# A change to a kernel

A Trainium2 kernel in raw Bass. Each change is traced through the code before it is run; then its result is given, and at the end why.

## The inputs

The reference program's inputs, by name, type and shape:

~~~text
x: float32 [100000, 64]
src: int32 [25000]
dst: int32 [25000]
edge_attr_3: float32 [25000, 3]
edge_weight: float32 [25000]
L0_gnn_w_proj: float32 [4, 64, 64]
L0_gnn_radial_score: float32 [4, 64]
L0_gnn_tangential_score: float32 [4, 64]
L0_gnn_radial_distance_scale: float32 []
L0_gnn_w_out: float32 [64, 64]
L1_gnn_nb_W: float32 [3, 64, 64]
L1_gnn_nb_b: float32 [3, 64]
L1_gnn_self_W: float32 [3, 64, 64]
L1_gnn_self_b: float32 [3, 64]
L1_gnn_att1_W: float32 [3, 128, 64]
L1_gnn_att1_b: float32 [3, 64]
L1_gnn_att2_W: float32 [3, 64, 1]
L1_gnn_att2_b: float32 [3, 1]
~~~

## The kernel

This version passes the check below. Parts that the changes do not touch are left out, as marked.

~~~python
from contextlib import ExitStack
import numpy as np
import concourse.bass as bass
from concourse import mybir
F32 = mybir.dt.float32
BF16 = mybir.dt.bfloat16
I32 = mybir.dt.int32
ALU = mybir.AluOpType
ACT = mybir.ActivationFunctionType
AX = mybir.AxisListType
ds = bass.ds
P = 128
N, F = 100000, 64
E = 25000
HEADS, LAYERS = 4, 3
H8 = 2 * HEADS
GAMMA, ZETA = -0.45, 1.05
LN_EPS = 1e-5
TE = 126
CARRY = TE
T = 200
HT = T // 2
SLOTS = T * TE
# ... lines 24 to 31 stand in the diff
OFFSET = 1 << 23
# ... lines 33 to 35 left out
T1 = 196
SL1 = T1 * P
RB1 = SL1 // 256
NC1 = T1 // C
# ... lines 40 to 42 left out
HC = 8
KC = T // HC
SCAN = KC * TE
RW = 8
DCH = 96
DB = NCH
DA = DCH - DB
TAILP = (N - P * RW * DCH) // (2 * RW)
assert P * RW * DCH + 2 * RW * TAILP == N
def build(nc, a, out):
    ctx = ExitStack()
    with ctx:
        def sb(name, shape, dt=F32):
            return ctx.enter_context(nc.sbuf_tensor(name, shape, dt))
        def sem(name):
            return ctx.enter_context(nc.semaphore(name))
        def dram(name, shape, dt=F32):
            return nc.dram_tensor(name, shape, dt, kind="Internal").ap()
# ... lines 61 to 67 stand in the diff
        flag_d = dram("tile_flags", (2, 2, T))
        pos_d = dram("position_of", (N, 1))
        x1_d = dram("x_after_layer0", (N, F))
        xt_d = [dram(f"layer_rows{l}", (SL1, F)) for l in range(2)]
        base_d = dram("base_rows", (NC1, P, C * F))
# ... lines 73 to 85 stand in the diff
        dstat = sb("dstat", [P, 3, 3, RW])
        KA, KB = b1[:, 0:512], b1[:, 512:1024]
        NI = b1[:, 1024:1536].bitcast(I32)
# ... lines 89 to 96 stand in the diff
        TR = b1[0:HT, 4400:4400 + 512].bitcast(I32)
        D1 = b1[0:HT, 4920:4920 + 512].bitcast(I32)
# ... lines 99 to 116 left out
        SMB = b2[0:RB1, 4100:4228].bitcast(BF16)
        PIX = [b2[0:RB1, 4300 + k * RB1:4300 + (k + 1) * RB1] for k in range(2)]
# ... lines 119 to 146 stand in the diff
        STg = [den[:, 2048 + k * 512:2560 + k * 512].rearrange("p (t e) -> p t e", e=P) for k in range(2)]
        IDS = den[0:64, 0:SCAN + 2]
# ... lines 149 to 159 left out
        CT = den[0:HT, 1424:1680].rearrange("r (q f) -> r q f", f=F)
# ... lines 161 to 164 left out
        bBuf = [tuple(regs[:, 6400 + (3 * k + i) * 512:6400 + (3 * k + i + 1) * 512].rearrange("p (r f) -> p r f", f=F) for i in range(3))
# ... lines 166 to 187 left out
        link, linkR, full, A1, A2r = [sb(n_, [1, RB1]) for n_ in ("link", "linkR", "full", "both_full", "both_fullR")]
# ... lines 189 to 192 left out
        DCc = sb("DCc", [P, T1])
        far_c = sb("far_c", [P, T1])
        farf = sb("farf", [P, T1])
        steps = sb("steps", [P, 256])
        row_of = sb("row_of", [P, 1])
        perm_i = [perm0, VAL1[:, :].bitcast(I32)]
# ... lines 199 to 201 left out
        tiny_c = sb("tiny_c", [P, 1])
# ... lines 203 to 209 stand in the diff
        bias3 = sb("bias3", [P, LAYERS])
        rscale = sb("rscale", [P, 1])
        wT = b1[0:F, 11100:11100 + 512]
        ident = sb("ident", [P, P])
        eps_c = sb("eps_c", [P, 1])
        bank = [ctx.enter_context(nc.psum_tensor(f"bank{i}", [P, 512], F32)) for i in range(8)]
        s = {}
        def signal(name):
            if name not in s:
                s[name] = sem(name)
            return s[name]
        def pipelined(eng, stages, n=NCH):
# ... lines 222 to 235 left out
        def staged(n, stages):
            for i in range(n + max(lag for lag, _ in stages)):
                for lag, fn in stages:
                    if 0 <= i - lag < n:
                        fn(i - lag)
        def flat8(t_, b):
            return t_[:, b].rearrange("p c d f -> p (c d f)")
        def pair_major(t_):
            return t_[:, 0:T1].rearrange("p (c h q) -> p q h c", q=2, h=2)
# ... lines 245 to 248 left out
        def early(c):
            return isinstance(c, int) and c < 2
        def tiles(c, shift=0):
            return slice(c * C + shift, c * C + shift + C) if isinstance(c, int) else ds(c * C + shift, C)
        def one(c, k):
            return slice(c * C + k, c * C + k + 1) if isinstance(c, int) else ds(c * C + k, 1)
        def bc(ap, n):
            return ap.unsqueeze(len(ap.shape)).broadcast_to([*ap.shape, n])
        ctx.enter_context(nc.allow_non_contiguous_dma(reason="columns of flags, biases and ends of tiles"))
        block = ctx.enter_context(nc.Block())
        def dense_rows(ap, c):
            if isinstance(c, int):
                return ap[0:P * RW * DCH, :].rearrange("(p c r) f -> c p r f", c=DCH, r=RW)[c]
            return ap[0:P * RW * DCH, :].rearrange("(p c r) f -> c p r f", c=DCH, r=RW)[ds(c, 1)].rearrange("o p r f -> (o p) r f")
        def dense_tail(ap, u):
            return ap[P * RW * DCH:N, :].rearrange("(p u r) f -> u p r f", u=2, r=RW)[u]
        dBuf = list(zip(dX, dC, dQ))
        assert all(len(range(k, DA + 2, 3)) == (DA + 2) // 3 for k in range(3))
        RUN_A, RUN_B = ("da", 0, 0), ("da", DA + 2, (DA + 2) // 3)
        LOOP_A, LOOP_B = ("dl", 0, 0), ("dl", DB, DB // 2)
        def dense_stores(k):
            return len(range(k, DA + 2, 3))
        def dense_first(v, tag, c, k, n, j, buf):
            X_, C_, _ = buf[k]
            v.wait_ge(signal(f"{tag[0]}_in{k}"), (j + (tag[2] + 1)) * 16)
            v.tensor_reduce(dstat[0:n, k, 0], X_[0:n], AX.X, ALU.add)
            v.drain()
            v.scalar_tensor_tensor(C_[0:n], dstat[0:n, k, 0].unsqueeze(2).broadcast_to([n, RW, F]), -1.0 / F,
                                   X_[0:n], ALU.mult, ALU.add).then_inc(signal(f"{tag[0]}_cen"), 1)
        def dense_second(v, tag, c, k, n, buf):
            v.wait_ge(signal(f"{tag[0]}_sq"), c + (tag[1] + 1))
            v.tensor_reduce(dstat[0:n, k, 1], buf[k][2][0:n], AX.X, ALU.add).then_inc(signal(f"{tag[0]}_var"), 1)
        def dense_third(v, tag, c, k, n, buf):
            X_, C_, _ = buf[k]
            v.wait_ge(signal(f"{tag[0]}_std"), c + (tag[1] + 1))
            v.reciprocal(dstat[0:n, k, 2], dstat[0:n, k, 2])
            v.drain()
            v.scalar_tensor_tensor(C_[0:n], C_[0:n], 0.0,
                                   dstat[0:n, k, 2].unsqueeze(2).broadcast_to([n, RW, F]), ALU.max, ALU.mult)
            v.drain()
            v.tensor_tensor(X_[0:n], X_[0:n], C_[0:n], ALU.add).then_inc(signal(f"{tag[0]}_done"), 1)
# ... lines 290 to 292 left out
        def dense_root(s_, tag, c, k, n, buf):
            s_.wait_ge(signal(f"{tag[0]}_var"), c + (tag[1] + 1))
            s_.activation(dstat[0:n, k, 2], dstat[0:n, k, 1], ACT.Sqrt, bias=eps_c[0:n, :], scale=1.0 / F).then_inc(signal(f"{tag[0]}_std"), 1)
        def dense_sp(sp, tag, src, dst):
            t_ = tag
            def load(c, k, j):
                if j is not None:
                    sp.wait_ge(signal(f"{t_[0]}_out{k}"), (j + t_[2]) * 16)
                if isinstance(c, int) and c >= DA:
                    sp.dma_start(dX[k][0:TAILP], dense_tail(src, c - DA)).then_inc(signal(f"{t_[0]}_in{k}"), 16)
                else:
                    sp.dma_start(dX[k], dense_rows(src, c)).then_inc(signal(f"{t_[0]}_in{k}"), 16)
            def store(c, k):
                sp.wait_ge(signal(f"{t_[0]}_done"), c + (t_[1] + 1))
                if isinstance(c, int) and c >= DA:
                    sp.dma_start(dense_tail(dst, c - DA), dX[k][0:TAILP]).then_inc(signal(f"{t_[0]}_out{k}"), 16)
                else:
                    sp.dma_start(dense_rows(dst, c), dX[k]).then_inc(signal(f"{t_[0]}_out{k}"), 16)
# ... lines 311 to 323 left out
        def dense_dve(v, tag):
# ... lines 325 to 341 left out
        def dense_act(s_, tag):
            t_, parts = tag, lambda c: P if not isinstance(c, int) or c < DA else TAILP
            dense_square(s_, t_, 0, 0, P, dBuf)
            turns = (DA - 1) // 3
            with s_.Fori(0, turns) as j:
                for k in range(3):
                    dense_square(s_, t_, j * 3 + k + 1, (k + 1) % 3, P, dBuf)
                    dense_root(s_, t_, j * 3 + k, k, P, dBuf)
            for c in range(3 * turns, DA + 2):
# ... lines 351 to 403 stand in the diff
            def step(c, b, j):
                if not early(c):
                    sp.wait_ge(signal(f"{tag}_made{b}"), j)
                off = 128 + c * 512
                src = node_d[o:o + 1, off:off + 512] if isinstance(c, int) else node_d[o:o + 1, ds(off, 512)]
                sp.dma_start(NB[b].rearrange("p t e -> p (t e)"), src.broadcast_to([P, 512])).then_inc(signal(f"{tag}_ids{b}"), 16)
            pipelined(sp, [(0, step)])
        def build_S_dve(v, tag, o):
            def step(c, b, j):
                v.wait_ge(signal(f"{tag}_ids{b}"), (j + 1) * 16)
                v.tensor_tensor(S[:, tiles(c), :], NB[b], bc(node[o][:, tiles(c)], P), ALU.is_equal).then_inc(signal(f"{tag}_made{b}"), 1)
# ... lines 415 to 418 left out
        def carry_dve(v, tag, i=0):
# ... lines 420 to 432 left out
            v.tensor_copy(CT.rearrange("r q f -> r (q f)"), bank[0][0:HT, 0:256]).then_inc(signal(f"{tag}_carry"), 1)
        def carry_pe(pe, tag, i=0):
            pe.wait_ge(signal(f"{tag}_carry"), 2 * i + 1)
            for q in range(4):
                ins = pe.transpose(bank[0][0:HT, q * F:(q + 1) * F], CF[:, q // 2, (q % 2) * HT:(q % 2 + 1) * HT], ident[0:F, 0:F])
            ins.then_inc(signal(f"{tag}_carry_t"), 1)
# ... lines 439 to 448 stand in the diff
                             at(node_d, 128, [[KC * 128, HC], [128, KC], [1, TE]])).then_inc(signal("scan_ids"), 16)
                sp.dma_start(IDS[rows, 0:1], at(node_d, TE - 1, [[KC * 128, HC], [1, 1]])).then_inc(signal("scan_ids"), 16)
                sp.dma_start(IDS[rows, SCAN + 1:SCAN + 2], at(node_d, 128 + KC * 128, [[KC * 128, HC], [1, 1]])).then_inc(signal("scan_ids"), 16)
            for n_ in range(2):
                sp.wait_ge(signal("ends_up"), n_ + 1)
                sp.dma_start(crow[0:1, 0:320], ccol[0:64, 0:5]).then_inc(signal("ends_row"), 16)
                sp.wait_ge(signal("carry_row"), n_ + 1)
                sp.dma_start(ccol[0:64, 5:7], carr[0:1, 0:128]).then_inc(signal("carry_col"), 16)
            sp.dma_start(FLB[0][:, :, :], at(flag_d, 0, [[0, F], [1, 2 * T]])).then_inc(signal("flags"), 16)
# ... lines 458 to 460 left out
        def L0_pool(g, top):
            def step(c, b, j):
# ... lines 463 to 469 stand in the diff
                g.wait_ge(signal(f"n_out{b}"), 16 * C * (NCH // 2))
            g.sem_inc(signal("x1_fixed"), 1)
# ... lines 472 to 477 left out
        def row_carry(v, n_, is_max):
            R = crow[0:1, 0:320].rearrange("o (q k) -> o q k", k=5)
            last, frst, lp, ln_, full = [R[:, :, k] for k in range(5)]
# ... lines 481 to 504 left out
            v.tensor_tensor_scan(O[:, 0:m, 1][:, ::-1], A2_[:, 0:m][:, ::-1], B2_[:, 0:m][:, ::-1], first, op0, op1)
# ... lines 506 to 543 stand in the diff
            v.drain()
# ... lines 545 to 571 left out
            for q in range(4):
                n_ = min(8, KC - 8 * q)
# ... lines 574 to 599 left out
            def renew(c, b, j):
                v.wait_ge(signal("n_proj"), c + 1)
# ... lines 602 to 622 stand in the diff
                s_.wait_ge(signal("sm_t"), q + 1)
                s_.activation(SLk[:, 4 * q:4 * q + n_, :], bank[q % 2][0:64, 0:n_ * P].rearrange("q (k e) -> q k e", e=P)[:, :, 0:TE], ACT.Copy).then_inc(signal("sm_in"), 1)
# ... lines 625 to 638 left out
                    s_.sem_inc(signal("turn"), 1)
# ... lines 640 to 645 left out
        def ends_act(s_, tag, c, b, j, base=0):
            s_.wait_ge(signal(f"{tag}_fl"), c + (base + 1))
            s_.sem_inc(signal("turn"), 1)
            s_.activation(FLS[:, tiles(c), :], bank[6 + b][0:F, 0:2 * C].rearrange("f (c k) -> f c k", k=2), ACT.Copy).then_inc(signal(f"{tag}_fl_c"), 1)
        def ends_pe(pe, tag, ready, c, b, j, base=0, base2=0):
# ... lines 651 to 653 left out
            pe.sem_inc(signal("turn"), 1)
            for k in range(C):
# ... lines 656 to 673 stand in the diff
                    pe.wait_ge(signal("sm_in"), q - 1)
                ins = pe.transpose(bank[q % 2][0:64, (k % 4) * P:(k % 4 + 1) * P], LGP[:, k * 64:(k + 1) * 64], ident[:, :])
# ... lines 676 to 721 left out
        def order1_tiles_sp(sp):
            sp.wait_ge(signal("decoded1"), 1)
            sp.dma_start(at(same_d, 0, [[256, RB1], [1, 256]]), SMB).then_inc(signal("flags1"), 16)
# ... lines 725 to 731 stand in the diff
                if i >= RING:
                    g.wait_ge(landed, ring_need(use, i - RING))
                for u in range(C * c, C * c + C):
# ... lines 735 to 741 stand in the diff
        def half_need(b, l, i):
# ... lines 743 to 749 stand in the diff
                b = c % 2
# ... lines 751 to 757 stand in the diff
# ... lines 758 to 766 left out
            for c in range(NC1):
                b = c % 2
                g.wait_ge(signal("q2_fin"), c + 1)
                for k in range(C):
                    u = tile_of(c, k)
                    g.indirect_dma_start(out, bass.IndirectOffsetOnAxis(ap=scat_i[1][:, u:u + 1], axis=0), SUM[b][:, k, :], None,
                                         bounds_check=top, oob_is_err=False).then_inc(signal(f"f_out{b}"), 16)
# ... lines 774 to 817 left out
                def store(c, l=l):
                    sp.wait_ge(signal("q_out"), l * NC1 + c + 1)
                    sp.dma_start(sums_of(xt_d[l], c), TS[:, c % 2]).then_inc(signal(f"q_stored{c % 2}"), 16)
                def load(c):
                    b = c % 3
                    if c >= 3:
                        sp.wait_ge(signal("q2_fin"), c - 2)
                    sp.dma_start(LR[b][0].rearrange("p k f -> p (k f)"), base_d[c]).then_inc(signal(f"q2_ld{b}"), 16)
                    for n_ in range(2):
                        sp.dma_start(LR[b][1 + n_], sums_of(xt_d[n_], c)).then_inc(signal(f"q2_ld{b}"), 16)
# ... lines 828 to 831 left out
                    sp.sem_inc(signal("table"), 1)
# ... lines 833 to 836 left out
        def L1_dve(v):
# ... lines 838 to 864 left out
            for c in range(NC1):
                b = c % 2
# ... lines 867 to 873 stand in the diff
# ... lines 874 to 989 left out
        def L1_act(s_):
            dense_act(s_, RUN_B)
            for l in range(LAYERS):
                order = order_of(l)
# ... lines 994 to 1000 stand in the diff
                    if l == 0:
                        s_.activation(ownT[:, 256 * c:256 * c + 256], bank[b][:, 0:256], ACT.Copy)
                    s_.activation(FT[b], bank[b][:, 256:512], ACT.Copy).then_inc(signal("h_e1"), 1)
# ... lines 1004 to 1024 left out
                def rows(c, l=l):
# ... lines 1026 to 1032 left out
        def L1_pe(pe):
# ... lines 1034 to 1038 left out
            for l in range(LAYERS):
                order = order_of(l)
                def turn(i, l=l, order=order):
# ... lines 1042 to 1118 left out
                staged(NC1, [(0, bring), (2, turn_z), (3, turn_back)])
# ... lines 1120 to 1131 stand in the diff
                half = slice(r * F, (r + 1) * F)
# ... lines 1133 to 1137 left out
                sp.dma_start(bias2[half, :], a["L1_gnn_att1_b"].rearrange("l f -> f l"), allow_slow_non_contiguous=True).then_inc(wi, 16)
# ... lines 1139 to 1147 stand in the diff
            sp.wait_ge(signal("sorted"), 1)
            for o in range(2):
                sp.dma_start(key_d[o].rearrange("(p j) -> p j", p=P), KA[:, o * SW:(o + 1) * SW]).then_inc(signal("keys_out"), 16)
            sp.wait_ge(signal("keys_out"), 32)
            sp.dma_start(TR[:, 0:254].rearrange("r (h j) -> r h j", h=2).bitcast(F32),
                         at(key_d, 0, [[TE, HT], [HT * TE, 2], [1, 127]])).then_inc(signal("keys_back"), 16)
            sp.dma_start(TR[:, 254:512].bitcast(F32), at(key_d, SORT - 1, [[256, HT], [1, 258]])).then_inc(signal("keys_back"), 16)
            sp.wait_ge(signal("decoded"), 1)
            sp.dma_start(at(node_d, 128, [[128, HT], [HT * 128, 2], [1, 128]]), NTt[:, 0:2, :]).then_inc(signal("nodes_out"), 16)
            for k, t_ in enumerate((NLt, FUt)):
                sp.dma_start(at(flag_d, k * T, [[1, HT], [HT, 2]]), t_[:, 0:2], allow_slow_non_contiguous=True).then_inc(signal("nodes_out"), 16)
# ... lines 1159 to 1174 stand in the diff
            v.memset(A2[:, :], 0.0)
            v.memset(wo[:, :], 0.0)
# ... lines 1177 to 1187 stand in the diff
            v.drain()
# ... lines 1189 to 1298 left out
            v.tensor_tensor(SN[:, 255:256], SN[:, 255:256], N48, ALU.mult)
# ... lines 1300 to 1315 stand in the diff
            v.tensor_copy(link[:, :], flags[0])
# ... lines 1317 to 1325 left out
            v.memset(A2r[:, :], 0.0)
# ... lines 1327 to 1333 stand in the diff
        def _(s_):
# ... lines 1335 to 1343 stand in the diff
        def _(pe):
            pe.wait_ge(signal("iotas"), 1)
            pe.wait_ge(signal("weights_in"), 16 * 16)
# ... lines 1347 to 1353 left out
            for turn in range(1, 8):
                src = (KA, KB)[end_side[7 + turn - 1]]
# ... lines 1356 to 1359 left out
                src = (KA, KB)[mid_side[turn - 1]]
# ... lines 1361 to 1384 left out
        def _(g):
            top = g.to_reg(N - 1)
# ... lines 1387 to 1401 left out
# ... lines 1402 to 1449 stand in the diff
mid_side, end_side = [], []
# ... lines 1451 to 1469 left out
~~~

## The check

Each version is built for the chip and then run in the instruction-level simulator with its race detector on. The run must end, and the outputs must be finite and agree with the reference within bounds. A version can fail by a data race, a semaphore race, a deadlock, NaN or inf, wrong values, a read of memory that it has not written, or a refusal by the build. The simulator fills memory that was never written with NaN and refuses most reads of bytes that still belong to an earlier tile. The race detector takes semaphore waits and drains, with what follows from them, as order. Queue order serves between TensorE's matmuls and transposes, except in the row-tile case below; on another engine it does not order a compute instruction's write after an earlier compute instruction's read, whatever the distance. It also counts as data races, when nothing orders them, two engines on one PSUM bank and 32-partition quadrant, reads included; two matmuls from different row tiles of one tiling mode into one bank and quadrant; and two Pool instructions in which different Q7 cores both read or both write the same 16 partitions, the cores being counted from each operand's start partition. A wait on an engine's compute instruction covers its earlier compute instructions. Most reads of SBUF or PSUM bytes last written under another tensor's name are refused, padding included.

## Change 1, to the kernel above

~~~diff
--- before.py
+++ after.py
@@ -24,8 +24,13 @@
 C = 4
 NCH = T // C
 RING = 5
-SMALL = 20
-NSM = T // SMALL
+DEEP = 24
+ROWF = 2 * F + 1
+GRP = 5
+NG = T // GRP
+EP_ = 125
+PAIRS_IN = 2 * 16 * T // RING
+ROWS_IN = PAIRS_IN + 16 * T // RING
 SORT = 32768
 SW = SORT // P
 HALF = N // 2
@@ -61,7 +66,7 @@
         def at(ap, offset, pattern):
             return bass.AP(tensor=ap.tensor, offset=offset, ap=pattern)
         key_d = dram("keys", (2, SORT))
-        pay_d = dram("payload", (E, 2))
+        e_d = dram("edge_rows", (E, ROWF))
         dstf_d = dram("dst_float", (E, 1))
         NTROW = 128 + T * 128 + 128
         node_d = dram("tile_nodes", (2, NTROW))
@@ -73,13 +78,13 @@
         row_d = dram("row_of_far_degree", (1, SL1), BF16)
         same_d = dram("same_as_before", (1, SL1), BF16)
         cross_d = dram("one_run_across", (1, 1))
-        big1 = sb("big1", [P, T, F])
-        big2 = sb("big2", [P, T, F])
+        big = sb("big", [P, T, ROWF])
+        big1, big2 = big[:, :, 0:F], big[:, :, F + 1:ROWF]
         regs = sb("regs", [P, T * F])
         den = sb("den", [P, 9 * RW * F + 192])
         S = regs[:, :].bitcast(BF16).rearrange("p (t e) -> p t e", e=P)
-        b2 = big2[:, :, :].rearrange("p t f -> p (t f)")
-        b1 = big1[:, :, :].rearrange("p t f -> p (t f)")
+        flat_big = big[:, :, :].rearrange("p t f -> p (t f)")
+        b1, b2 = flat_big[:, 0:T * F], flat_big[:, T * F:2 * T * F]
         dX = [den[:, (3 * k) * 512:(3 * k + 1) * 512].rearrange("p (r f) -> p r f", f=F) for k in range(3)]
         dC = [den[:, (3 * k + 1) * 512:(3 * k + 2) * 512].rearrange("p (r f) -> p r f", f=F) for k in range(3)]
         dQ = [den[:, (3 * k + 2) * 512:(3 * k + 3) * 512].rearrange("p (r f) -> p r f", f=F) for k in range(3)]
@@ -89,8 +94,6 @@
         NF = b1[:, 1536:2048]
         EI = b1[:, 2048:2560].bitcast(I32)
         T1t, T2t = b1[:, 2560:3072], b1[:, 3072:3584]
-        EW = b1[:, 3584:3840]
-        PAYT = b1[:, 3840:4352].rearrange("p (j w) -> p j w", w=2)
         SG = b1[:, 4352:4368]
         PI = b1[:, 4368:4369].bitcast(I32)
         PB = b1[:, 4369:4376].bitcast(I32)
@@ -119,28 +122,29 @@
         PADT = b1[0:1, 9700:9828]
         INIT = b1[0:100, 10000:11000]
         node = [sb("node0", [P, T])]
-        scat_i = [sb(f"scat_i{o}", [P, n_], I32) for o, n_ in enumerate((T + 8, T1))]
-        own_i = [sb(f"own_i{o}", [P, n_], I32) for o, n_ in enumerate((T + 8, T1))]
-        far_i = [sb(f"far_i{o}", [P, n_], I32) for o, n_ in enumerate((T + 8, T1))]
+        scat_i = [sb(f"scat_i{o}", [P, n_], I32) for o, n_ in enumerate((T, T1))]
+        own_i = sb("own_i", [P, T1], I32)
+        far_i = sb("far_i", [P, T1], I32)
         pos_i = sb("pos_i", [P, T1], I32)
-        wneg = sb("wneg", [P, T])
-        perm0 = b2[:, 0:T].bitcast(I32)
-        payg = b2[:, 416:816].rearrange("p (t w) -> p t w", w=2)
+        perm0 = sb("perm0", [P, T], I32)
         posn = b2[:, 1416:1416 + T1].bitcast(I32)
         stepn = b2[:, 1700:1956].bitcast(I32)
-        small_v = sb("small_v", [P, 2, SMALL, 2])
-        small_i = sb("small_i", [P, 2, SMALL], I32)
         G = sb("G", [P, 2, C, 2, F])
         XC = sb("XC", [P, 2, C, 2, F])
         SQ = sb("SQ", [P, 2, C, 2, F])
         VS = sb("VS", [P, 2, C, F])
         TS = sb("TS", [P, 2, C, F])
         stat = sb("stat", [P, 2, 3, 2 * C])
-        idx_s = sb("idx_s", [P, 2, 2, C], I32)
+        idx_s = sb("idx_s", [P, 2, C], I32)
+        Gf = G[:, :, :, :, :].rearrange("p b c d f -> p (b c d f)")
+        by_e = [Gf[:, k * T:(k + 1) * T].bitcast(I32) for k in range(2)]
+        w_e = Gf[:, 2 * T:3 * T]
+        GR = regs[:, 0:DEEP * 8 * F].rearrange("p (r c d f) -> p r c d f", c=C, d=2, f=F)
+        ROW = b2[:, 6000:6000 + 2 * C * ROWF].rearrange("p (b c f) -> p b c f", b=2, f=ROWF)
+        DT = [regs[0:F + 1, k * GRP * P:(k + 1) * GRP * P] for k in range(2)]
         SE = sb("SE", [P, T, 2])
         Zs = [t_[:, :, :, :, :].rearrange("p b c d f -> p (b c d f)").rearrange("p (c h f) -> p c h f", c=C, f=F) for t_ in (G, XC)]
         ZTs = [SQ[:, :, :, :, :].rearrange("p b c d f -> p (b c d f)"), den[:, 1024:2048]]
-        LG = den[:, 3200:4800].rearrange("p (t h) -> p t h", h=H8)
         LGP = regs[:, 9480:9480 + T * H8]
         BT = den[:, 3200:4000].rearrange("p (t h) -> p t h", h=HEADS)
         NB = [den[:, k * 512:(k + 1) * 512].rearrange("p (t e) -> p t e", e=P) for k in range(2)]
@@ -203,7 +207,7 @@
         wp4 = sb("wp4", [P, HEADS, F])
         wm = sb("wm", [P, 2, F])
         rsT = sb("rsT", [F, H8])
-        A2 = sb("A2", [P, 2 * H8])
+        A2 = sb("A2", [P, H8])
         wo = sb("wo", [P, P])
         bias1 = sb("bias1", [P, 2, LAYERS])
         bias2 = sb("bias2", [P, LAYERS])
@@ -351,53 +355,49 @@
                 if c + 1 < DA + 2:
                     dense_square(s_, t_, c + 1, (c + 1) % 3, parts(c + 1), dBuf)
                 dense_root(s_, t_, c, c % 3, parts(c), dBuf)
-        def dense_in_loop_sp(sp, tag, src, dst, buf, others=()):
-            def load(c, b, j):
-                if not early(c):
-                    sp.wait_ge(signal(f"{tag[0]}_out{b}"), (j + tag[2]) * 16)
-                sp.dma_start(buf[b][0], dense_rows(src, c + DA)).then_inc(signal(f"{tag[0]}_in{b}"), 16)
-            def store(c, b, j):
-                sp.wait_ge(signal(f"{tag[0]}_done"), c + (tag[1] + 1))
-                sp.dma_start(dense_rows(dst, c + DA), buf[b][0]).then_inc(signal(f"{tag[0]}_out{b}"), 16)
-            pipelined(sp, [(0, load), (1, store), *others])
-        def gather_pair(g, top, tag, table):
-            def step(c, b, j):
-                g.wait_ge(signal(f"{tag}_free{b}"), j + 1)
-                g.sem_inc(signal("turn"), 1)
-                for k in range(C):
-                    for d in range(2):
-                        g.indirect_dma_start(G[:, b, k, d, :], None, table,
-                                             bass.IndirectOffsetOnAxis(ap=idx_s[:, b, d, k:k + 1], axis=0),
-                                             bounds_check=top, oob_is_err=False).then_inc(signal(f"{tag}_in{b}"), 16)
-            pipelined(g, [(0, step)])
-        def stage_indices(v, tag, idx, c, b):
-            for d, ix in enumerate(idx[:-1]):
-                v.tensor_copy(idx_s[:, b, d, :], ix[:, tiles(c)])
-            v.tensor_copy(idx_s[:, b, len(idx) - 1, :], idx[-1][:, tiles(c)]).then_inc(signal(f"{tag}_free{b}"), 1)
-        def norm_dve(v, tag, c, b, j, dtag, buf):
+        def pairs_sp(sp):
+            for c in range(NCH + 1):
+                if c < NCH:
+                    b = c % 2
+                    if c >= 2:
+                        sp.wait_ge(signal(f"dl_out{b}"), 16 * (c // 2))
+                    sp.dma_start(dBuf[b][0], dense_rows(a["x"], c + DA)).then_inc(signal(f"dl_in{b}"), 16)
+                if c:
+                    e, b = c - 1, (c - 1) % 2
+                    sp.wait_ge(signal("g_row"), e + 1)
+                    sp.dma_start(at(e_d, e * C * ROWF, [[T * ROWF, EP_], [1, C * ROWF]]),
+                                 ROW[0:EP_, b].rearrange("p c f -> p (c f)")).then_inc(signal(f"e_out{b}"), 16)
+                    sp.wait_ge(signal("dl_done"), e + 1)
+                    sp.dma_start(dense_rows(x1_d, e + DA), dBuf[b][0]).then_inc(signal(f"dl_out{b}"), 16)
+            for b in range(2):
+                sp.wait_ge(signal(f"dl_out{b}"), 16 * (NCH // 2))
+        def norm_dve(v, tag, c, b, dtag, buf, rows):
             flat = lambda t_: t_[:, b].rearrange("p c d f -> p (c d) f")
-            v.wait_ge(signal(f"{tag}_in{b}"), (j + 1) * (32 * C))
-            v.tensor_reduce(stat[:, b, 0], flat(G), AX.X, ALU.add)
-            v.drain()
-            v.scalar_tensor_tensor(flat(XC), bc(stat[:, b, 0], F), -1.0 / F, flat(G), ALU.mult, ALU.add).then_inc(signal(f"{tag}_cen"), 1)
-            if not (isinstance(c, int) and c == 0):
-                dense_third(v, dtag, c + (-1), 1 - b, P, buf)
+            v.tensor_reduce(stat[:, b, 0], rows, AX.X, ALU.add)
+            v.drain()
+            v.scalar_tensor_tensor(flat(XC), bc(stat[:, b, 0], F), -1.0 / F, rows, ALU.mult, ALU.add).then_inc(signal(f"{tag}_cen"), 1)
+            if c:
+                dense_third(v, dtag, c - 1, 1 - b, P, buf)
             v.wait_ge(signal(f"{tag}_sq"), c + 1)
             v.tensor_reduce(stat[:, b, 1], flat(SQ), AX.X, ALU.add).then_inc(signal(f"{tag}_var"), 1)
-            dense_first(v, dtag, c, b, P, j, buf)
+            dense_first(v, dtag, c, b, P, c // 2, buf)
             v.wait_ge(signal(f"{tag}_std"), c + 1)
             v.reciprocal(stat[:, b, 2], stat[:, b, 2])
             v.drain()
             v.scalar_tensor_tensor(flat(XC), flat(XC), 0.0, bc(stat[:, b, 2], F), ALU.max, ALU.mult)
             v.drain()
-        def norm_act(s_, tag, c, b, j, dtag, buf):
-            if not (isinstance(c, int) and c == 0):
-                dense_root(s_, dtag, c + (-1), 1 - b, P, buf)
+        def norm_act(s_, tag, c, b, dtag, buf):
+            if c:
+                dense_root(s_, dtag, c - 1, 1 - b, P, buf)
             s_.wait_ge(signal(f"{tag}_cen"), c + 1)
             s_.activation(SQ[:, b], XC[:, b], ACT.Square).then_inc(signal(f"{tag}_sq"), 1)
             s_.wait_ge(signal(f"{tag}_var"), c + 1)
             s_.activation(stat[:, b, 2], stat[:, b, 1], ACT.Sqrt, bias=eps_c[:, :], scale=1.0 / F).then_inc(signal(f"{tag}_std"), 1)
             dense_square(s_, dtag, c, b, P, buf)
+        def pair_need(c):
+            return (32 * C) * (c // RING + 1)
+        def rows_need(q):
+            return PAIRS_IN + (16 * GRP) * (q // RING + 1)
         def pairs(ap):
             return ap.rearrange("p c f -> p (c f)")
         def build_S_sp(sp, tag, o):
@@ -439,10 +439,8 @@
         def carry_sp(sp, tag, big, i=0):
             sp.wait_ge(signal(f"{tag}_carry"), 2 * i + 2)
             for q in range(4):
-                sp.dma_start(big[CARRY + q // 2:CARRY + q // 2 + 1, (q % 2) * HT:(q % 2 + 1) * HT, :].rearrange("o t f -> o (t f)"),
-                             CT[:, q, :]).then_inc(signal(f"{tag}_carried"), 16)
+                sp.dma_start(big[CARRY + q // 2:CARRY + q // 2 + 1, (q % 2) * HT:(q % 2 + 1) * HT, :], CT[:, q, :]).then_inc(signal(f"{tag}_carried"), 16)
         def L0_sp(sp):
-            sp.wait_ge(signal("sm_lg"), 1)
             for h in range(H8):
                 rows = slice(h * HC, (h + 1) * HC)
                 sp.dma_start(IDS[rows, 1:SCAN + 1].rearrange("c (k e) -> c k e", k=KC),
@@ -463,7 +461,7 @@
                 g.wait_ge(signal("n_rows"), c + 1)
                 g.sem_inc(signal("turn"), 1)
                 for k in range(C):
-                    g.indirect_dma_start(x1_d, bass.IndirectOffsetOnAxis(ap=idx_s[:, b, 0, k:k + 1], axis=0), G[:, b, k, 0, :], None,
+                    g.indirect_dma_start(x1_d, bass.IndirectOffsetOnAxis(ap=idx_s[:, b, k:k + 1], axis=0), G[:, b, k, 0, :], None,
                                          bounds_check=top, oob_is_err=False).then_inc(signal(f"n_out{b}"), 16)
             pipelined(g, [(0, step)])
             for b in range(2):
@@ -506,38 +504,24 @@
             v.drain().then_inc(signal("carry_row"), 1)
             v.wait_ge(signal("carry_col"), 16 * (n_ + 1))
         def L0_dve(v):
-            v.wait_ge(signal("payload_in"), 1)
-            v.wait_ge(signal("nodes_out"), 16 * 5)
-            v.wait_ge(signal("weights_in"), 16 * 16)
+            v.wait_ge(signal("e_in"), 16 * 3)
+            for c in range(NCH):
+                b = c % 2
+                v.wait_ge(signal(f"ring{c % RING}"), pair_need(c))
+                rows = GR[:, c % DEEP]
+                norm_dve(v, "g", c, b, LOOP_A, dBuf, rows.rearrange("p c d f -> p (c d) f"))
+                if c >= 2:
+                    v.wait_ge(signal(f"e_out{b}"), 16 * (c // 2))
+                v.tensor_tensor(ROW[:, b, :, 0:F], XC[:, b, :, 1, :], XC[:, b, :, 0, :], ALU.subtract)
+                v.tensor_copy(ROW[:, b, :, F], w_e[:, tiles(c)])
+                v.tensor_tensor(ROW[:, b, :, F + 1:], rows[:, :, 0, :], XC[:, b, :, 0, :], ALU.add).then_inc(signal("g_row"), 1)
+                dense_second(v, LOOP_A, c, b, P, dBuf)
+            dense_third(v, LOOP_A, NCH - 1, 1, P, dBuf)
+            dense_dve(v, RUN_A)
             for k in range(3):
                 v.wait_ge(signal(f"da_out{k}"), 16 * dense_stores(k))
-            v.tensor_scalar(wneg[:, :], payg[:, :, 1], rscale[:, 0:1], -1.0, ALU.mult, ALU.mult)
-            v.drain()
-            idx = (own_i[0], far_i[0])
-            for b in range(2):
-                stage_indices(v, "g", idx, b, b)
-            def step(c, b, j):
-                norm_dve(v, "g", c, b, j, LOOP_A, dBuf)
-                if not early(c):
-                    v.wait_ge(signal("g_raw"), c - 1)
-                v.tensor_tensor(VS[:, b], XC[:, b, :, 1, :], XC[:, b, :, 0, :], ALU.subtract).then_inc(signal("g_dl"), 1)
-                v.tensor_tensor(big2[:, tiles(c), :], G[:, b, :, 0, :], XC[:, b, :, 0, :], ALU.add)
-                v.drain()
-                stage_indices(v, "g", idx, c + 2, b)
-                dense_second(v, LOOP_A, c, b, P, dBuf)
-            pipelined(v, [(0, step)])
-            dense_third(v, LOOP_A, NCH - 1, 1, P, dBuf)
-            for b in range(2):
-                v.wait_ge(signal(f"dl_out{b}"), 16 * (NCH // 2))
-            v.wait_ge(signal("g_raw"), NCH)
-            LGc, LPv = LG.rearrange("p (c k) h -> p h k c", c=HC), LGP.rearrange("p (k h c) -> p h k c", k=KC, h=H8)
-            wv = wneg[:, :].rearrange("p (c k) -> p k c", c=HC)
-            for h in range(H8):
-                if h < HEADS:
-                    v.tensor_tensor(LPv[:, h], LGc[:, h], wv, ALU.add)
-                else:
-                    v.tensor_copy(LPv[:, h], LGc[:, h])
-            v.drain().then_inc(signal("sm_lg"), 1)
+            v.wait_ge(signal("nodes_out"), 16 * 5)
+            v.wait_ge(signal("lg_ready"), NG)
             v.wait_ge(signal("scan_ids"), 16 * 24)
             v.tensor_tensor(SAME, IDS[:, 1:SCAN + 2], IDS[:, 0:SCAN + 1], ALU.is_equal)
             v.tensor_tensor(ccol[0:64, 4:5], IDS[:, 1:2], IDS[:, SCAN:SCAN + 1], ALU.is_equal)
@@ -602,21 +586,28 @@
                 if not early(c):
                     v.wait_ge(signal(f"n_out{b}"), j * (16 * C))
                 v.tensor_tensor(G[:, b, :, 0, :], bank[4 + b][:, 0:C * F].rearrange("p (c f) -> p c f", f=F), big2[:, tiles(c), :], ALU.add)
-                v.tensor_copy(idx_s[:, b, 0, :], scat_i[0][:, tiles(c)])
+                v.tensor_copy(idx_s[:, b, :], scat_i[0][:, tiles(c)])
                 v.drain().then_inc(signal("n_rows"), 1)
             pipelined(v, [(0, guard), (2, renew)])
         def L0_act(s_):
-            def step(c, b, j):
-                norm_act(s_, "g", c, b, j, LOOP_A, dBuf)
-                s_.wait_ge(signal("g_tp"), c + 1)
-                s_.activation(pairs(TS[:, b]), bank[b][:, 0:C * F], ACT.Copy).then_inc(signal("g_dt"), 1)
-                s_.activation(big1[:, tiles(c), :], VS[:, b], ACT.Copy)
-                s_.wait_ge(signal("g_lg"), c + 1)
-                s_.sem_inc(signal("turn"), 1)
-                s_.activation(LG[:, tiles(c), :], bank[2 + b][:, 0:C * H8].rearrange("p (c h) -> p c h", h=H8), ACT.Copy).then_inc(signal("g_raw"), 1)
             s_.wait_ge(signal("scores_c"), 2)
-            pipelined(s_, [(0, step)])
+            for c in range(NCH):
+                norm_act(s_, "g", c, c % 2, LOOP_A, dBuf)
             dense_root(s_, LOOP_A, NCH - 1, 1, P, dBuf)
+            dense_act(s_, RUN_A)
+            def rows_t(q):
+                b = q % 2
+                s_.wait_ge(signal("d_tp"), q + 1)
+                if q >= 2:
+                    s_.wait_ge(signal("d_lg"), q - 1)
+                s_.activation(DT[b][:, 0:3 * P], bank[2 * b][0:F + 1, 0:3 * P], ACT.Copy)
+                s_.activation(DT[b][:, 3 * P:5 * P], bank[2 * b + 1][0:F + 1, 0:2 * P], ACT.Copy).then_inc(signal("d_ev"), 1)
+            def logits(q):
+                s_.wait_ge(signal("d_lg"), q + 1)
+                s_.activation(LGPk[:, q % GRP * GRP:(q % GRP + 1) * GRP, :, q // GRP],
+                              bank[4 + q % 2][:, 0:GRP * H8].rearrange("p (k h) -> p k h", h=H8), ACT.Copy).then_inc(signal("lg_ready"), 1)
+            LGPk = LGP.rearrange("p (k h c) -> p k h c", k=KC, h=H8)
+            staged(NG, [(0, rows_t), (1, logits)])
             SLk = SL.rearrange("q (k e) -> q k e", e=TE)
             for q in range(7):
                 n_ = min(4, KC - 4 * q)
@@ -656,18 +647,26 @@
                 ins = pe.matmul(bank[6 + b][0:F, 2 * k:2 * k + 2], VS[:, b, k, :], SE[:, one(c, k), :].rearrange("p o k -> p (o k)"), start=True, stop=True)
             ins.then_inc(signal(f"{tag}_fl"), 1)
         def L0_pe(pe):
-            def turn(c, b, j):
-                pe.wait_ge(signal("g_dl"), c + 1)
-                for q in range(C // 2):
-                    ins = pe.transpose(bank[b][:, q * P:(q + 1) * P], pairs(VS[:, b, 2 * q:2 * q + 2, :]), ident[:, :])
-                ins.then_inc(signal("g_tp"), 1)
-                pe.wait_ge(signal("g_dt"), c + 1)
-                for q in range(C // 2):
-                    ins = pe.matmul(bank[2 + b][:, q * 2 * H8:(q + 1) * 2 * H8], pairs(TS[:, b, 2 * q:2 * q + 2, :]), A2[:, :], start=True, stop=True)
-                ins.then_inc(signal("g_lg"), 1)
+            def turn(q):
+                b = q % 2
+                pe.wait_ge(signal(f"ring{q % RING}"), rows_need(q))
+                if q >= 2:
+                    pe.wait_ge(signal("d_ev"), q - 1)
+                for k in range(GRP):
+                    ins = pe.transpose(bank[2 * b + k // 3][0:F + 1, (k % 3) * P:(k % 3 + 1) * P], big[:, q * GRP + k, 0:F + 1], ident[:, :])
+                ins.then_inc(signal("d_tp"), 1)
+            def score(q):
+                b = q % 2
+                pe.wait_ge(signal("d_ev"), q + 1)
+                if q >= 2:
+                    pe.wait_ge(signal("lg_ready"), q - 1)
+                for k in range(GRP):
+                    ins = pe.matmul(bank[4 + b][:, k * H8:(k + 1) * H8], DT[b][:, k * P:(k + 1) * P], A2[0:F + 1, :], start=True, stop=True)
+                ins.then_inc(signal("d_lg"), 1)
             pe.wait_ge(signal("scores_c"), 2)
-            pipelined(pe, [(0, turn)])
-            pe.wait_ge(signal("sm_lg"), 1)
+            pe.wait_ge(signal("scale_in"), 1)
+            staged(NG, [(0, turn), (1, score)])
+            pe.wait_ge(signal("lg_ready"), NG)
             for k in range(KC):
                 q = k // 4
                 if q >= 2 and k % 4 == 0:
@@ -725,7 +724,7 @@
             sp.dma_start(cross_d, smr[48:49, 256:257]).then_inc(signal("flags1"), 16)
         def ring_need(use, i):
             k = i % RING
-            return (16 * C) * (use * len(range(k, NC1, RING)) + i // RING + 1)
+            return ROWS_IN + (16 * C) * (use * len(range(k, NC1, RING)) + i // RING + 1)
         def ahead(g, use, order, issue):
             for i, c in enumerate(order):
                 landed = signal(f"ring{i % RING}")
@@ -735,7 +734,7 @@
                     issue(u).then_inc(landed, 16)
         def ahead_done(eng, use):
             for k in range(RING):
-                eng.wait_ge(signal(f"ring{k}"), (16 * C) * ((use + 1) * len(range(k, NC1, RING))))
+                eng.wait_ge(signal(f"ring{k}"), ROWS_IN + (16 * C) * ((use + 1) * len(range(k, NC1, RING))))
         FORWARD, REVERSED = list(range(NC1)), list(range(NC1))[::-1]
         def order_of(l):
             return REVERSED if l else FORWARD
@@ -743,7 +742,7 @@
             return 16 * (l * len(range(b, NC1, 2)) + i // 2 + 1)
         def L1_pool(g, top):
             ahead(g, USE_POS, FORWARD, lambda u: g.indirect_dma_start(
-                DCc[:, u:u + 1], None, pos_d, bass.IndirectOffsetOnAxis(ap=far_i[1][:, u:u + 1], axis=0), bounds_check=top, oob_is_err=False))
+                DCc[:, u:u + 1], None, pos_d, bass.IndirectOffsetOnAxis(ap=far_i[:, u:u + 1], axis=0), bounds_check=top, oob_is_err=False))
             ahead_done(g, USE_POS)
             g.sem_inc(signal("pos_in"), 1)
             for c in range(NC1):
@@ -751,7 +750,7 @@
                 if c >= 2:
                     g.wait_ge(signal("h_base"), c - 1)
                 for k in range(C):
-                    for d, ix in enumerate((own_i[1], far_i[1])):
+                    for d, ix in enumerate((own_i, far_i)):
                         grp, u = d * C + k, tile_of(c, k)
                         g.indirect_dma_start(G[:, b, grp // 2, grp % 2, :], None, x1_d, bass.IndirectOffsetOnAxis(ap=ix[:, u:u + 1], axis=0),
                                              bounds_check=top, oob_is_err=False).then_inc(signal(f"h_in{b}"), 16)
@@ -867,7 +866,8 @@
                 if c >= 2:
                     v.wait_ge(signal("h_t"), c - 1)
                     v.wait_ge(signal("h_cc"), c - 1)
-                norm_dve(v, "h", c, b, c // 2, LOOP_B, bBuf)
+                v.wait_ge(signal(f"h_in{b}"), (c // 2 + 1) * (32 * C))
+                norm_dve(v, "h", c, b, LOOP_B, bBuf, G[:, b].rearrange("p c d f -> p (c d) f"))
                 if c >= 2:
                     v.wait_ge(signal(f"h_stored{b}"), (c // 2) * 16)
                 v.tensor_tensor(VS[:, b].rearrange("p k f -> p (k f)"), flat8(G, b)[:, 0:256], flat8(XC, b)[:, 0:256], ALU.add).then_inc(signal("h_base"), 1)
@@ -994,7 +994,7 @@
                 def fill(i, l=l, order=order):
                     c, b = order[i], i % 2
                     if l == 0:
-                        norm_act(s_, "h", c, b, c // 2, LOOP_B, bBuf)
+                        norm_act(s_, "h", c, b, LOOP_B, bBuf)
                         s_.wait_ge(signal("h_xc"), c + 1)
                         s_.activation(far[:, C * c:C * c + C, :].rearrange("p k f -> p (k f)"), flat8(XC, b)[:, 256:512], ACT.Copy).then_inc(signal("h_cc"), 1)
                     s_.wait_ge(signal("h_t"), l * NC1 + i + 1)
@@ -1120,12 +1120,14 @@
         @block.sync
         def _(sp):
             sp.wait_ge(signal("pads_set"), 1)
+            for k, name in enumerate(("dst", "src")):
+                sp.dma_start(by_e[k][0:EP_, :], a[name].rearrange("(p t) -> p t", t=T)).then_inc(signal("e_in"), 16)
+            sp.wait_ge(signal("pads_set"), 2)
             full, part = E // SW, E % SW
             for o, name in enumerate(("dst", "src")):
                 sp.dma_start(NI[0:full, o * SW:(o + 1) * SW], a[name][0:full * SW].rearrange("(p j) -> p j", j=SW)).then_inc(signal("ids_in"), 16)
                 sp.dma_start(NI[full:full + 1, o * SW:o * SW + part], a[name][full * SW:E].rearrange("(p j) -> p j", p=1)).then_inc(signal("ids_in"), 16)
-            sp.dma_start(EW[0:full, :], a["edge_weight"][0:full * SW].rearrange("(p j) -> p j", j=SW)).then_inc(signal("ids_in"), 16)
-            sp.dma_start(EW[full:full + 1, 0:part], a["edge_weight"][full * SW:E].rearrange("(p j) -> p j", p=1)).then_inc(signal("ids_in"), 16)
+            sp.dma_start(w_e[0:EP_, :], a["edge_weight"].rearrange("(p t) -> p t", t=T)).then_inc(signal("e_in"), 16)
             wi = signal("weights_in")
             wpj, wout = a["L0_gnn_w_proj"], a["L0_gnn_w_out"]
             for r in range(2):
@@ -1139,9 +1141,7 @@
                 sp.dma_start(rsT[:, r * HEADS:(r + 1) * HEADS], a[("L0_gnn_radial_score", "L0_gnn_tangential_score")[r]].rearrange("h f -> f h"), allow_slow_non_contiguous=True).then_inc(wi, 16)
             sp.dma_start(bias3[:, :], at(a["L1_gnn_att2_b"], 0, [[0, P], [1, LAYERS]])).then_inc(wi, 16)
             sp.dma_start(rscale[:, :], at(a["L0_gnn_radial_distance_scale"], 0, [[0, P], [1, 1]])).then_inc(wi, 16)
-            sp.wait_ge(signal("payload_made"), 1)
-            sp.dma_start(pay_d[0:full * SW, :].rearrange("(p j) w -> p j w", j=SW), PAYT[0:full]).then_inc(signal("tables_out"), 16)
-            sp.dma_start(pay_d[full * SW:E, :].rearrange("(p j) w -> p j w", p=1), PAYT[full:full + 1, 0:part, :]).then_inc(signal("tables_out"), 16)
+            sp.wait_ge(signal("floats_made"), 1)
             sp.dma_start(dstf_d[0:full * SW, :].rearrange("(p j) w -> p (j w)", j=SW), NF[0:full, 0:SW]).then_inc(signal("tables_out"), 16)
             sp.dma_start(dstf_d[full * SW:E, :].rearrange("(p j) w -> p (j w)", p=1), NF[full:full + 1, 0:part]).then_inc(signal("tables_out"), 16)
             sp.dma_start(pos_d.rearrange("(p j) w -> p (j w)", p=100), INIT).then_inc(signal("tables_out"), 16)
@@ -1159,16 +1159,16 @@
             for off in (0, 128 + T * 128):
                 sp.dma_start(at(node_d, off, [[NTROW, 1], [1, 128]]), PADT).then_inc(signal("nodes_out"), 16)
             order1_tiles_sp(sp)
+            pairs_sp(sp)
             dense_sp(sp, RUN_A, a["x"], x1_d)
-            dense_in_loop_sp(sp, LOOP_A, a["x"], x1_d, dBuf)
             L0_sp(sp)
             L1_sp(sp)
             sp.wait_ge(signal("nodes_out"), 16 * 5)
-            sp.wait_ge(signal("tables_out"), 16 * 5)
+            sp.wait_ge(signal("tables_out"), 16 * 3)
         @block.vector
         def _(v):
+            v.memset(Gf[:, 0:3 * T], 0.0).then_inc(signal("pads_set"), 1)
             v.memset(NI, N)
-            v.memset(EW, 0.0)
             v.memset(eps_c[:, :], LN_EPS)
             v.memset(PADT, -1.0)
             v.memset(tiny_c[:, :], 1e-6)
@@ -1177,11 +1177,9 @@
             v.memset(INIT, float(SL1 + 256))
             v.memset(SIt, NOWHERE)
             v.memset(Et, 0.0).then_inc(signal("pads_set"), 1)
-            v.wait_ge(signal("ids_in"), 16 * 6)
+            v.wait_ge(signal("ids_in"), 16 * 4)
             v.tensor_copy(NF, NI)
-            v.drain()
-            v.tensor_copy(PAYT[:, :, 0], NF[:, SW:2 * SW])
-            v.tensor_copy(PAYT[:, :, 1], EW).then_inc(signal("payload_made"), 1)
+            v.drain().then_inc(signal("floats_made"), 1)
             v.tensor_scalar(T1t, NF, float(HALF), None, ALU.is_ge)
             v.tensor_scalar(KA, NF, float(-HALF), None, ALU.add)
             v.tensor_scalar(KB, NF, -1.0, float(HALF - 1), ALU.mult, ALU.add)
@@ -1300,16 +1298,13 @@
             v.drain()
             v.scalar_tensor_tensor(SC, SN, FAR, NP[:, 1:257], ALU.mult, ALU.add)
             v.drain().then_inc(signal("decoded1"), 1)
-            for ix in (scat_i[0], own_i[0], far_i[0]):
-                v.memset(ix[:, T:], 0)
             v.wait_ge(signal("tiles_turned"), 1)
             v.tensor_copy(node[0][:, :], bank[0][:, 0:T])
-            v.tensor_scalar(own_i[0][:, 0:T], bank[0][:, 0:T], float(N - 1), None, ALU.min)
             v.tensor_copy(scat_i[0][:, 0:T], bank[1][:, 0:T])
             v.tensor_copy(perm_i[0][:, 0:T], bank[2][:, 0:T])
             v.wait_ge(signal("tiles_turned"), 2)
             halves = lambda b_: b_[:, 0:T1].rearrange("p (q h c) -> p q h c", q=2, h=2)
-            v.tensor_scalar(pair_major(own_i[1]), halves(bank[5]), float(N - 1), None, ALU.min)
+            v.tensor_scalar(pair_major(own_i), halves(bank[5]), float(N - 1), None, ALU.min)
             v.tensor_copy(pair_major(scat_i[1]), halves(bank[3]))
             v.tensor_copy(pair_major(perm_i[1]), halves(bank[4]))
             flags = [bank[5][0:1, 200 + k * RB1:200 + (k + 1) * RB1] for k in range(3)]
@@ -1327,7 +1322,12 @@
             v.drain()
             v.tensor_tensor(A2r[:, 0:RB1 - 1], linkR[:, 0:RB1 - 1], full[:, 1:RB1], ALU.mult)
             v.drain().then_inc(signal("indices_ready"), 1)
-            dense_dve(v, RUN_A)
+            v.wait_ge(signal("weights_in"), 16 * 16)
+            v.wait_ge(signal("scores_c"), 2)
+            v.memset(A2[F:F + 1, :], 0.0)
+            v.drain()
+            v.tensor_scalar(A2[F:F + 1, 0:HEADS], rscale[F:F + 1, :].broadcast_to([1, HEADS]), -1.0, None, ALU.mult)
+            v.drain().then_inc(signal("scale_in"), 1)
             L0_dve(v)
             L1_dve(v)
         @block.scalar
@@ -1335,9 +1335,7 @@
             s_.wait_ge(signal("scores_t"), 1)
             s_.activation(wT, bank[6][0:F, :], ACT.Copy).then_inc(signal("scores_c"), 1)
             s_.wait_ge(signal("scores_t"), 2)
-            s_.activation(A2[0:F, 0:H8], bank[7][0:F, 0:H8], ACT.Copy)
-            s_.activation(A2[F:P, H8:], bank[7][F:P, 0:H8], ACT.Copy).then_inc(signal("scores_c"), 1)
-            dense_act(s_, RUN_A)
+            s_.activation(A2[0:F, :], bank[7][0:F, 0:H8], ACT.Copy).then_inc(signal("scores_c"), 1)
             L0_act(s_)
             L1_act(s_)
         @block.tensor
@@ -1402,48 +1400,39 @@
             g.affine_select(PIX[0][:, 0:49], PIX[0][:, 0:49], [[-1, 49]], ALU.not_equal, 1.0, base=0, channel_multiplier=1)
             g.affine_select(PIX[1], PIX[1], [[1, RB1]], ALU.not_equal, 1.0, base=-146, channel_multiplier=1)
             g.drain().then_inc(signal("iotas"), 1)
-            def narrow(before, idx, slot_v, gather_from=None, into=None, scatter_to=None, source=None, w=1, units=NSM, size=SMALL):
-                slot_v, slot_i = slot_v[:, :, 0:size], small_i[:, :, 0:size]
-                def take(b, c):
-                    if into is not None:
-                        sl = slice(c * size, (c + 1) * size) if isinstance(c, int) else ds(c * size, size)
-                        g.tensor_copy(into[:, sl], slot_v[:, b] if len(into.shape) == 3 else slot_v[:, b, :, 0])
-                def issue(b, c):
-                    sl = slice(c * size, (c + 1) * size) if isinstance(c, int) else ds(c * size, size)
-                    g.tensor_copy(slot_i[:, b], idx[:, sl])
-                    if source is not None:
-                        g.tensor_copy(slot_v[:, b], source[:, sl])
-                    g.drain()
-                    for k in range(size):
-                        off = bass.IndirectOffsetOnAxis(ap=slot_i[:, b, k:k + 1], axis=0)
-                        if gather_from is not None:
-                            g.indirect_dma_start(slot_v[:, b, k], None, gather_from, off, bounds_check=top, oob_is_err=False).then_inc(signal(f"narrow{b}"), 16)
-                        else:
-                            g.indirect_dma_start(scatter_to, off, slot_v[:, b, k], None, bounds_check=top, oob_is_err=False).then_inc(signal(f"narrow{b}"), 16)
-                for b in range(2):
-                    issue(b, b)
-                with g.Fori(1, units // 2) as j:
-                    for b in range(2):
-                        g.wait_ge(signal(f"narrow{b}"), j * (16 * size) + 16 * before)
-                        g.sem_inc(signal("turn"), 1)
-                        take(b, j * 2 + (b - 2))
-                        g.drain()
-                        issue(b, j * 2 + b)
-                for b in range(2):
-                    g.wait_ge(signal(f"narrow{b}"), 16 * (size * (units // 2) + before))
-                    take(b, units - 2 + b)
-                g.drain()
+            g.wait_ge(signal("e_in"), 16 * 3)
+            for c in range(NCH):
+                landed = signal(f"ring{c % RING}")
+                if c >= RING:
+                    g.wait_ge(landed, pair_need(c - RING))
+                if c >= DEEP:
+                    g.wait_ge(signal("g_row"), c - DEEP + 1)
+                for k in range(C):
+                    for d in range(2):
+                        g.indirect_dma_start(GR[:, c % DEEP, k, d, :], None, a["x"],
+                                             bass.IndirectOffsetOnAxis(ap=by_e[d][:, c * C + k:c * C + k + 1], axis=0),
+                                             bounds_check=top, oob_is_err=False).then_inc(landed, 16)
             g.wait_ge(signal("indices_ready"), 1)
-            g.wait_ge(signal("tables_out"), 16 * 5)
-            narrow(0, perm_i[0], small_v, gather_from=pay_d, into=payg, w=2)
-            g.tensor_copy(far_i[0][:, 0:T], payg[:, :, 0]).then_inc(signal("payload_in"), 1)
-            gather_pair(g, top, "g", a["x"])
+            g.wait_ge(signal("tables_out"), 16 * 3)
+            g.wait_ge(signal("nodes_out"), 16 * 5)
+            g.wait_ge(signal("flags1"), 32)
+            for b in range(2):
+                g.wait_ge(signal(f"e_out{b}"), 16 * (NCH // 2))
+            for q in range(NG):
+                landed = signal(f"ring{q % RING}")
+                if q >= RING:
+                    g.wait_ge(landed, rows_need(q - RING))
+                for t in range(q * GRP, (q + 1) * GRP):
+                    g.indirect_dma_start(big[:, t, :], None, e_d, bass.IndirectOffsetOnAxis(ap=perm0[:, t:t + 1], axis=0),
+                                         bounds_check=top, oob_is_err=False).then_inc(landed, 16)
+            for k in range(RING):
+                g.wait_ge(signal(f"ring{k}"), ROWS_IN)
             ahead(g, USE_DST, FORWARD, lambda u: g.indirect_dma_start(
                 farf[:, u:u + 1], None, dstf_d, bass.IndirectOffsetOnAxis(ap=perm_i[1][:, u:u + 1], axis=0), bounds_check=top, oob_is_err=False))
             ahead(g, USE_PUT, FORWARD, lambda u: g.indirect_dma_start(
                 pos_d, bass.IndirectOffsetOnAxis(ap=scat_i[1][:, u:u + 1], axis=0), posv[:, u:u + 1], None, bounds_check=top, oob_is_err=False))
             ahead_done(g, USE_PUT)
-            g.tensor_copy(far_i[1][:, :], farf[:, :])
+            g.tensor_copy(far_i[:, :], farf[:, :])
             g.drain()
             L0_pool(g, top)
             L1_pool(g, top)
~~~

### Trace

1. Hunks in order.
- Constants: `DEEP`=24, `ROWF`=129, `GRP`=5, `NG`=40, `EP_`=125, `PAIRS_IN`=1280, `ROWS_IN`=1920; `NCH`=50.
- `e_d` (E,129) replaces `pay_d`.
- `big` [P,200,129] replaces `big1`/`big2`, which become column views; `b1`, `b2` are flat views.
- `EW`, `PAYT` go.
- Index tiles shrink; `perm0` is its own tensor; `by_e`, `w_e` lie on `G`; `GR`, `DT` on `regs`; `ROW` on `b2`; `LG` goes.
- `A2` becomes [P,8].
- `pairs_sp` is new; `norm_dve` takes `rows` and loses its input wait; `pair_need`, `rows_need`.
- `carry_sp` access pattern; `L0_sp` loses its `sm_lg` wait.
- `idx_s` loses a dimension.
- `L0_dve`: new loop, `dense_dve(RUN_A)` moved behind it.
- `L0_act`, `L0_pe`: banks 0-3 into `DT`, banks 4/5 into `LGP`; `d_tp`, `d_ev`, `d_lg`, `lg_ready`.
- `ring_need`, `ahead_done` add `ROWS_IN`; renames; the `h_in` wait moves out.
- SP: `e_in` loads, `pads_set` 1 and 2, new counts, `pairs_sp` before `dense_sp`.
- Vector: memset of `Gf`, `floats_made`, `A2` row 64, `scale_in`.
- Pool: `narrow` and `gather_pair` go; pair gathers into `GR`, row gathers into `big`.

2. Counts. `e_in` gets three DMAs, 48, waited as `16 * 3`. `ids_in` has four DMAs left, `tables_out` three. Each ring semaphore serves 10 chunks × 8 gathers × 16 = 1280 = `PAIRS_IN`; `pair_need(0)`=128, `pair_need(27)`=768, `pair_need(49)`=1280. Chunk c is issued after `pair_need(c - RING)`, so one chunk per ring is in flight. Row gathers: 8 groups × 5 × 16 = 640, total 1920; `rows_need(0)`=1360, `rows_need(39)`=1920. Group 0 has no ring wait of its own; it follows `e_out` at 400, which follows `g_row` 50 and the vector waits on `pair_need(45..49)`. All counts agree.

3. Space. `big` adds 800 B, `perm0` 800 B; `wneg` alone returns 800 B. With `small_v`, `small_i` and the index tiles counted too, there is no growth. `ROW` is `b2[6000:7032]`, `GR` is `regs[0:12288]`, `DT` is `regs[0:1280]`, `LGP` is `regs[9480:11080]`; all are in range.

4. Does `GR` get overwritten early? Slot c%24 is refilled after `g_row` ≥ c−23, incremented by the last reader of `rows`, which covers the earlier readers. For c=24 that is chunk 0, for c=49 chunk 25. Closed. `bBuf` at `regs[6400:]` overlaps `GR` but belongs to `LOOP_B`, later. Whether the sort uses `regs` during the early gathers lies in omitted lines.

5. First reads. `by_e`, `w_e` are `Gf[0:600]`, memset before `pads_set` 1, then loaded on 125 partitions; partitions 125-127 hold index 0, a valid row. `pads_set` is raised 1 then 2 by one engine. `e_d` row p·200+t is written for p<125, t in 4e..4e+3: 125×200 = 25000 rows, all covered. `A2[0:64]` comes from ScalarE; row 64 is memset after `scores_c` 2, which also separates it from that copy. `rscale[64:65]` is loaded on all partitions. Partition 64 starts a quadrant.

6. `ROW[b]` reuse. The write at c waits `e_out{b}` ≥ 16·(c//2): c=2 needs the store of chunk 0, c=49 needs 24 stores on b=1. Closed. `ROW` against earlier `b2` views: `SMB` (4100-4228) and `PIX` (from 4300) lie below 6000; others are not printed.

7. New vector neighbours: `XC[b]` is read by the two `ROW` tensor_tensors at c and rewritten by `norm_dve` at c+2. Between them stand the drains of `norm_dve` at c+1. Ordered. After the last chunk, `dense_third(49)` has drains before `dense_dve`.

8. Removed wait `sm_lg` in `L0_sp`. `IDS` is `den[0:64, 0:3152]`, overlapping `dBuf` (`den[0:4608]`). SP now issues `dense_sp(RUN_A)` and then at once the `IDS` loads. The printed `store` waits on `da_done` and issues a DMA that reads `dX[k]`; `dX[0]` is `den[0:512]`, `dX[1]` is 1536-2048, `dX[2]` begins at 3072. DA=46, so stores 45, 46, 47 read `dX[0]`, `dX[1][0:TAILP]`, `dX[2][0:TAILP]`, TAILP=106. The Trainium skill, "DMA: Bandwidth & Descriptors", states that two DMAs from one queue are not ordered without the completion semaphore. So the loads race with those stores unless `dense_sp` ends with `da_out` waits. Its tail, lines 311-323, is left out. The earlier code placed `dense_in_loop_sp` loads into `dBuf[0]`, `dBuf[1]` directly after it, with no wait for `early(c)`, which is consistent with closing waits there; `pairs_sp` ends the same way. Nothing printed decides it.

9. The reverse order, `LOOP_A` before `RUN_A`. SP waits `dl_out{b}` ≥ 400 before `dense_sp` loads; `dl_done` 50 covers the vector reads of `dX`. `dC`, `dQ`, `dstat`: ScalarE's `dense_root(49)` precedes `dl_std`, which `dense_third(49)` waits on; RUN_A's squares wait on vector signals after it. Closed.

10. Row gathers overwrite all of `big`, hence every `b1`/`b2` view. Pool waits `indices_ready`, `tables_out` (`NF`, `INIT`), `nodes_out`, `flags1` 32 (`SMB`), `e_out` (`ROW`). Other readers include `wT` and `PIX`. `wT` is read by TensorE before `scores_t` 2, which reaches the vector engine through `scores_c` 2 and Pool through `g_row` and `e_out`. `keys_out`/`keys_back` precede decoding. `flags1` shows two printed increments; line numbers 724 and the hunk's first line are adjacent, so 32 is the full count shown. `perm_i[1]` is on `VAL1`, and `posv` is read after the gathers; where they are defined is left out. `posn`, `stepn` at `b2[1416:1956]` are overwritten; their readers are not printed.

11. Skipped indices. `oob_is_err=False` with `bounds_check=top`=99999, while `e_d` has 25000 rows. Padded `perm0` values were applied to `pay_d` (E rows) under the same bound; their values come from omitted lines. A skipped row would keep older `big` bytes under the same tensor name, or NaN where unwritten; the printed code does not fix the values.

12. PSUM. Transpose of `big[:, t, 0:65]` gives 65 partitions × 128 columns, three per bank (384), two in the next. `turn(q)` waits `d_ev` ≥ q−1: q=2 needs the copies of q=0 from banks 0,1. `score(q)` waits `lg_ready` ≥ q−1 for bank 4+b. `rows_t(q)` waits `d_lg` ≥ q−1 before rewriting `DT[b]`. PE order is turn(0), turn(1), score(0), turn(2); ScalarE order is rows_t(0), rows_t(1), logits(0); no cycle. The vector reads of banks 0-5 precede `scale_in`, which PE awaits. After `lg_ready` 40, banks 0/1 were copied by earlier ScalarE instructions, covered.

13. `DT` and `LGP` overwrite `GR` bytes. ScalarE's writes follow `d_tp`, the row gathers, `e_out`, `g_row` 50: all `GR` reads are done.

14. Values. Logit = difference·A2 + w·(−rscale) for the first four heads, as `wneg` gave. Tile t = 5q+k; chunk t//25 = q//5; k index (q%5)·5+k. This matches `(c k)` with KC=25. The dst row equals the former own row.

15. Weighing. No printed line shows a fault. The open places, among them the end of `dense_sp` and views inside `big`, rest on omitted lines. The riskiest new access is the gather into `big[:, t, :]`, closed by the `e_out`, `nodes_out`, `tables_out` and `flags1` waits before it. A pass is forecast, with a data race on `den` the likeliest alternative.

Verdict before the run: it passes the check (chance of passing: 57 in 100).

### Result

The version passed the check.

## Why change 1 passed

A near version failed with a semaphore race:

~~~text
SemaphoreRace: PE (I-12129) waits for semaphore $172 ring0 >= 1920, which can be met by Pool (I-18879) (incremented it to 1856), Pool (I-18880) (incremented it to 1872), Pool (I-18881) (incremented it to 1888), Pool (I-18882) (incremented it to 1904), Pool (I-18883) (incremented it to 1920) and also by Pool (I-18879) (incremented it to 1856), Pool (I-18880) (incremented it to 1872), Pool (I-18881) (incremented it to 1888), Pool (I-18882) (incremented it to 1904), Pool (I-18883) (incremented it to 1920), Pool (I-18908) (incremented it to 1936), Pool (I-18909) (incremented it to 1952), Pool (I-18910) (incremented it to 1968), Pool (I-18911) (incremented it to 1984), Pool (I-18929) (incremented [cut]
~~~

From that version to this one:

~~~diff
--- before.py
+++ after.py
@@ -1426,4 +1426,6 @@
                     g.indirect_dma_start(big[:, t, :], None, e_d, bass.IndirectOffsetOnAxis(ap=perm0[:, t:t + 1], axis=0),
                                          bounds_check=top, oob_is_err=False).then_inc(landed, 16)
+            for k in range(RING):
+                g.wait_ge(signal(f"ring{k}"), ROWS_IN)
             ahead(g, USE_DST, FORWARD, lambda u: g.indirect_dma_start(
                 farf[:, u:u + 1], None, dstf_d, bass.IndirectOffsetOnAxis(ap=perm_i[1][:, u:u + 1], axis=0), bounds_check=top, oob_is_err=False))
~~~

The weakest place is the seam on `ring0`..`ring4` between the new row gathers and the first `ahead` call. TensorE waits `pe.wait_ge(signal(f"ring{q % RING}"), rows_need(q))`. For q=35 that is `ring0` at 1280 + 80·8 = 1920. Group 35's five gathers raise it from 1840 to 1920, matching I-18879 to I-18883.

`ahead` waits only `if i >= RING`. In the near version its first chunk therefore added C=4 increments to `ring0` while group 35 could still be in flight. These are I-18908 to I-18911, 1936 to 1984: the message does not name their source, but in Pool's printed order that chunk makes the next four increments of `ring0` after group 35. Either of the message's two sets, group 35's increments alone or those together with the later ones, could meet the wait of I-12129.

The rule comes from the Trainium skill, "DMA: Bandwidth & Descriptors": when DMAs in flight share a semaphore, a later one's completions can fill the count before the earlier data has landed. On a chip the transposes could read tiles 175-179 of `big` early (not run).

The passing version has `g.wait_ge(signal(f"ring{k}"), ROWS_IN)` for all five rings before `ahead`. Pool issues nothing more on a ring until it reaches 1920, so only row gathers meet that value. The earlier kernel had no row gathers on these semaphores, so this seam did not exist.

The trace in hindsight. The forecast was right, but the trace never tested the wait the near version lacked. Step 2's counts recompute (1280, 768, 1360, 1920) and it closed the pairs-to-rows seam. It skipped the rows-to-`ahead` seam and the `ROWS_IN` waits; step 15 named the row gathers into `big` riskiest but checked only the waits before them, not the count that signals their landing.

Step 6 is false in "others are not printed": `posn` (`b2` 1416-1612) and `stepn` (1700-1956) are printed, both below 6000.

Left-out lines carried, among others, step 4 (whether the sort uses `regs` during the early gathers), step 8 (end of `dense_sp`), step 10 (`wT` read "before `scores_t` 2", `PIX` never closed, `VAL1`, `posv`, the readers of `posn` and `stepn`) and step 11 (padded `perm0`). The pass settles these for the simulator only: no race on `regs`, `den` or `big`, no unwritten read.

To carry over. When a change lets a new phase of DMAs count on semaphores that a later phase reuses, check every seam: the next phase's first DMA on each semaphore must be ordered after the increments that the earlier phase's waits count, or after those waits, since loops of the `if i >= RING` kind leave the first trips unguarded.
